# A change to a kernel

A Trainium2 kernel in Tile. Each change is traced through the code before it is run; then its result is given, and at the end why.

## The inputs

The reference program's inputs, by name, type and shape:

~~~text
L0_attn_hidden_states: float32 [8, 512, 256]
L0_attn_attention_mask: float32 [4, 256]
L0_attn_rel_embeddings: float32 [128, 256]
L0_attn_Wq: float32 [256, 256]
L0_attn_bq: float32 [256]
L0_attn_Wk: float32 [256, 256]
L0_attn_bk: float32 [256]
L0_attn_Wv: float32 [256, 256]
L0_attn_bv: float32 [256]
L0_attn_Wo: float32 [256, 256]
L0_attn_bo: float32 [256]
L0_attn_ln_scale: float32 [256]
L0_attn_ln_bias: float32 [256]
L0_ffn_W1: float32 [1024, 256]
L0_ffn_b1: float32 [1024]
L0_ffn_W2: float32 [256, 1024]
L0_ffn_b2: float32 [256]
L0_ffn_scale: float32 []
L1_attn_Wqkv: float32 [768, 256]
L1_attn_bqkv: float32 [768]
L1_attn_Wproj: float32 [256, 256]
L1_attn_bproj: float32 [256]
L1_ffn_router_weight: float32 [32, 256]
L1_ffn_router_bias: float32 [32]
L1_ffn_gate_w: float32 [32, 128, 256]
L1_ffn_up_w: float32 [32, 128, 256]
L1_ffn_down_w: float32 [32, 256, 128]
L1_ffn_shared_gate_w: float32 [256, 256]
L1_ffn_shared_up_w: float32 [256, 256]
L1_ffn_shared_down_w: float32 [256, 256]
~~~

## The kernel

This version passes the check below. Parts that the changes do not touch are left out, as marked.

~~~python
from collections import deque
from contextlib import ExitStack
from functools import partial
from itertools import cycle
import numpy as np
import concourse.bass as bass
import concourse.tile as tile
from concourse import mybir
from concourse._compat import with_exitstack
from concourse.masks import make_identity
F32 = mybir.dt.float32
I32 = mybir.dt.int32
# ... lines 13 to 16 left out
PSUM = bass.MemoryType.PSUM
DRAM = bass.MemoryType.DRAM
P = 128
B, S, H = 8, 512, 256
NT = S // P
# ... lines 22 to 102 left out
NE = 32
TOPK = 4
ROUTE_SCALE = 2.5
LOW = -3.0e38
NTOK = B * S
NB = B * NT
NS = NTOK * TOPK // P + NE
# ... lines 110 to 129 left out
        on = self.pattern[self.n % len(self.pattern)]
# ... lines 131 to 135 left out
def _transpose_rows(nc, psum, evac, outT, tiles, ident):
    n = len(tiles)
    for k in range(NK):
        pt = psum.tile([P, S], F32, tag="misc", name="pt")
        for i, t in enumerate(tiles):
            nc.tensor.transpose(pt[:, i * P : (i + 1) * P], t[:, k * P : (k + 1) * P], ident)
        evac(outT[:, k, :], pt[:, : n * P])
def _l0_attention(nc, tc, a, x, ident, mhalf, carry, prefetch):
    with ExitStack() as ctx:
# ... lines 145 to 149 left out
        ps_t = pool("a_pst", 2, space=PSUM)
# ... lines 151 to 164 left out
        def misc(name):
            if now < 0:
                return ps_t.tile([P, S], F32, tag="pst", name=name)
            return ps_m.tile([P, S], F32, tag="misc", name=name)
        def busy(n, w):
            idle = misc("idle")
            for _ in range(n):
                nc.tensor.matmul(idle, w[:, :P], w[:, :S], start=True, stop=True)
        def turn(b, k):
            pt = misc("pt")
            for t in range(NT):
                nc.tensor.transpose(pt[:, t * P : (t + 1) * P], xns[b % 3][:, t, k * P : (k + 1) * P], ident)
# ... lines 177 to 199 left out
        def projection(b, g):
            pqs = {}
            def half(w, n, scale, part):
                if part == 0:
# ... lines 204 to 215 left out
                for m in (n, n + 1):
                    nc.scalar.activation(sm[b, g][m], pqs[n], AF.Identity, bias=bias[:, m, g : g + 1], scale=scale)
            return [partial(half, wq, 0, -SCALE), partial(half, wk, 2, 1.0)]
        first = projection(0, 0)
        with tc.tile_pool(name="a_pos", bufs=1) as pp:
# ... lines 221 to 267 left out
            def products():
                for (w, name), e0 in (((wq, "bq"), HD), ((wk, "bk"), HD + 2)):
                    for n, f in enumerate(ends):
                        e = e0 + n
                        for part in (w[:, 0], w[:, 1], b_rows[name]):
                            prod = pp.tile([P, NH, HD], F32, tag="prod", name="prod", bufs=4)
                            nc.gpsimd.tensor_tensor(prod, part[:, :, :HD], f, ALU.mult)
                            nc.vector.tensor_reduce(
                                part[:, :, e : e + 1].rearrange("p h e -> p (h e)"), prod, AX.X, ALU.add
# ... lines 277 to 279 left out
            def bias_columns(n, name, e):
# ... lines 281 to 283 left out
                for g in range(NG):
                    c = NG * n + g
                    nc.tensor.matmul(
                        pb[:, c : c + 1],
                        row[:, 4 * g : 4 * g + 4, :].rearrange("p h e -> p (h e)"),
                        ident[:, 0:1],
# ... lines 290 to 292 left out
            with tc.manual_schedule():
# ... lines 294 to 321 left out
                for _ in range(3):
# ... lines 323 to 329 left out
                for _ in some:
# ... lines 331 to 347 left out
        steps = [(b, g, i, p) for b in range(B) for g in range(NG) for i in range(NT) for p in range(2)]
        wins, totals = {}, {}
        reads, adds = [], []
        cns = {b: [] for b in range(B)}
# ... lines 352 to 407 left out
        def products(n):
# ... lines 409 to 412 left out
            def part(side_, c0, c1):
# ... lines 414 to 418 left out
            parts = [partial(part, side_, c0, c1) for side_, c0, c1 in ((0, 0, cut), (1, cut, S)) if c0 < c1]
            return scs, parts
        def near_keys(n, j, sc):
            i = steps[n][2]
            lo, hi, c0, c1 = near(i)
            for m in range(lo, hi):
                nc.tensor.matmul(
                    sc[:, m * P : (m + 1) * P],
                    wins[n + 2 * (m - i)][1][:, j, (i - m + 1) * P : (i - m + 2) * P],
                    ident,
# ... lines 429 to 433 left out
        def weights(n, j, sc):
# ... lines 435 to 440 left out
            nc.scalar.activation(e, e, AF.Exp, bias=low, scale=-1.0, accum_out=totals[b, g // 2][:, i, r : r + 1])
            return e
        def turned(es):
            banks = [ps_t.tile([P, S], F32, tag="pst", name="et_ps") for _ in range(2)]
            for j, e in enumerate(es):
                for m in range(NT):
                    for f, bank in enumerate(banks):
                        rs, c = slice(64 * f, 64 * f + 64), (j * NT + m) * 64
                        nc.tensor.transpose(bank[:, c : c + 64], e[rs, m * P : (m + 1) * P], ident[rs, rs])
# ... lines 450 to 453 left out
        def weigh(n, ets, part):
            b, g, i, _ = steps[n]
            odd = g % 2 == 1
            for m in range(2 * part, 2 * part + 2):
# ... lines 458 to 466 left out
            if part == 0 or i < NT - 1 or not odd:
# ... lines 468 to 477 left out
        def divide(b, c, wide):
            spread = ps_m.tile([P, S], F32, tag="misc", name="spread")
            for i in range(NT):
                nc.tensor.transpose(spread[:, i * P : (i + 1) * P], wide[:, i, :], ident)
            nc.vector.tensor_tensor(c, c, spread, ALU.mult)
            cns[b].append(c)
        def finish(b):
            xn = xns[b % 3]
            stats = []
            def out(t, bank, pool):
                po = bank("po")
                for g in range(NC):
                    nc.tensor.matmul(
                        po[:, :H], cns[b][g][:, t * P : (t + 1) * P], wo[:, g, :], start=g == 0, stop=g == NC - 1
                    )
                nc.vector.tensor_tensor(xn[:, t, :], xn[:, t, :], po[:, :H], ALU.add)
# ... lines 494 to 503 left out
        plan, quotients = {}, {b: deque() for b in range(B)}
# ... lines 505 to 507 left out
        for b in range(B):
# ... lines 509 to 513 left out
            if b + 1 == B:
                rest.extend(done)
                continue
# ... lines 517 to 521 left out
        with tc.manual_schedule():
# ... lines 523 to 531 left out
            for now in range(len(steps) + 3):
# ... lines 533 to 557 left out
                if n % 2 and len(ets) >= 4:
                    four = [ets.popleft() for _ in range(4)]
# ... lines 560 to 570 left out
class _FFN:
    def __init__(self, nc, tc, a, x, ident, mhalf, carry, dram, rows):
        self.nc, self.tc, self.a, self.x, self.ident, self.mhalf = nc, tc, a, x, ident, mhalf
# ... lines 574 to 577 left out
        self.scale = carry.tile([P, 1], F32, tag="scale", name="scale")
        self.token_rows = [dram.tile([16, H], F32, tag=f"token_rows{n}", name=f"token_rows{n}") for n in range(2)]
        self.xn, self.xnT, self.stats, self.w = {}, {}, {}, {}
    def constants(self, *_):
# ... lines 582 to 584 left out
        nc.sync.dma_start(self.scale, a["lora_scale"].partition_broadcast(P))
    def load(self, *_):
# ... lines 587 to 589 left out
    def load2(self, *_):
# ... lines 591 to 615 left out
    def even_rows(self, b, half, pool, tag):
        even = pool.tile([P, 4, H], F32, tag=tag, name="even")
        rows = self.token_rows[b % 2].rearrange("(i two) c -> two i c", two=2)[0]
        self.nc.sync.dma_start(even, rows[4 * half : 4 * half + 4].partition_broadcast(P))
        return even
    def spread_first(self, *_):
# ... lines 622 to 627 left out
    def turn(self, b, k, bank, pool):
# ... lines 629 to 633 left out
        for t in range(NT):
            nc.tensor.transpose(pt[:, t * P : (t + 1) * P], self.xn[b][:, t, k * P : (k + 1) * P], self.ident)
        self.evac(xnT[:, k, :], pt)
        if k == NK - 1:
            self.odd = self.carry.tile([P, NK, 8], F32, tag="odd", name="odd", bufs=2)
            nc.vector.tensor_scalar(self.odd, xnT[:, :, 2:17:2], self.scale, None, ALU.mult)
# ... lines 640 to 658 left out
    def run(self, rest, after):
        nc, tc, x, rows = self.nc, self.tc, self.x, self.rows
        with ExitStack() as ctx:
# ... lines 662 to 679 left out
            def output(b, t):
                po = ps_o.tile([P, S], F32, tag="pso", name="po")
                for f in range(NF):
                    nc.tensor.matmul(
                        po[:, :H], hT[:, f, t * P : (t + 1) * P], self.w[b][2][:, f, :], start=f == 0, stop=f == NF - 1
                    )
                nc.vector.tensor_tensor(x[b][:, t, :], x[b][:, t, :], po[:, :H], ALU.add)
            def fill(n):
                part = slice(n * NS // B, (n + 1) * NS // B)
                to = rows.rearrange("(s p) c -> p s c", p=P)[:, part]
                filled.append(nc.sync.dma_start(to, empty.unsqueeze(1).to_broadcast([P, NS // B, ROW])))
# ... lines 691 to 697 left out
            with tc.manual_schedule():
# ... lines 699 to 703 left out
                for b in range(B):
                    hT = sb.tile([P, NF, S], F32, tag="hT", name="hT")
                    for f in range(NF):
# ... lines 707 to 712 left out
                        if b == B - 1:
# ... lines 714 to 721 left out
                            continue
# ... lines 723 to 728 left out
                        elif f == 7 and b == B - 2:
# ... lines 730 to 732 left out
                    for t in range(NT):
                        output(b, t)
                        if b + 1 < B:
# ... lines 736 to 739 left out
def _halves(x, u):
    h, p = divmod(u, B // 2)
    return [x[2 * p + r][:, 2 * h + t, :] for r in range(2) for t in range(2)]
class _L1Inputs:
# ... lines 744 to 758 left out
    def measure(self, u):
        self.stats[u] = _batch_norm_stats(self.nc, self.wp, _halves(self.x, u), 1e-5, self.mhalf)
# ... lines 761 to 765 left out
    def norm(self, u):
        rstd, shift = self.stats.pop(u)
        xl = self.xl[u] = self.wp.tile([P, NT, H], F32, tag="xl", name="xl")
        for t, rows in enumerate(_halves(self.x, u)):
            self.nc.scalar.activation(
                xl[:, t, :], rows, AF.Identity, bias=shift[:, t : t + 1], scale=rstd[:, t : t + 1]
            )
def _l1(nc, tc, a, x, out, ident, mhalf, rows, results, filled, inputs, early):
    U = B
    seen = lambda u: 4 if u % 4 < 2 else 8
    with ExitStack() as ctx:
# ... lines 777 to 784 left out
        ps_o = banks.enter_context(tc.tile_pool(name="m_pso", bufs=1, space=PSUM))
        vec = nc.vector
        shares = early.tile([P, NB, TOPK], F32, tag="shares", name="shares")
# ... lines 788 to 809 left out
        rb, before, earlier, pages, through = (
            consts[n] for n in ("router_bias", "before", "earlier", "pages", "through")
        )
        dest = wp.tile([P, NB, TOPK], I32, tag="dest", name="dest")
# ... lines 814 to 819 left out
        pay = wp.tile([P, NT, TOPK, ROW], F32, tag="pay", name="pay")
# ... lines 821 to 833 left out
        def scatter(group, to, index, source, last):
            ins = nc.gpsimd.indirect_dma_start(
                to, bass.IndirectOffsetOnAxis(ap=index, axis=0), source, None, bounds_check=last
# ... lines 837 to 845 left out
        waiting = deque()
        def busy(n):
            idle = quick("idle")
            for _ in range(n):
# ... lines 850 to 855 left out
        prods, sums, sc, softs, values, turned = {}, {}, {}, {}, {}, {}
# ... lines 857 to 864 left out
        def turn1(u, c):
# ... lines 866 to 868 left out
            for t in range(NT):
                nc.tensor.transpose(pt[:, t * P : (t + 1) * P], inputs.xl[u][:, t, c * P : (c + 1) * P], ident)
# ... lines 871 to 898 left out
        def multiplied(u, m):
            n, r = of_row(u, m)
            p = prods[u, m] = ap.tile([P, NK, 2, S // 2], F32, tag="prod", name="prod", bufs=5)
            two = lambda w: w.rearrange("p c (r s) -> p c r s", r=2)
            vec.tensor_tensor(
                p, two(q[u]), two(k[n])[:, :, r, :].unsqueeze(2).to_broadcast([P, NK, 2, S // 2]), ALU.mult
            )
        def summed(u, g):
# ... lines 907 to 917 left out
            sums[u, g] = ap.tile([P, S], F32, tag="sum", name="sum")
            nc.scalar.copy(sums[u, g], ps)
        def scored(u, g):
# ... lines 921 to 923 left out
            for t in range(NT):
                nc.tensor.transpose(pt[:, t * P : (t + 1) * P], sums[u, g][:, t * P : (t + 1) * P], ident)
# ... lines 926 to 929 left out
        def softmax1(u):
# ... lines 931 to 934 left out
            nc.scalar.activation(s, s, AF.Exp, scale=HD**-0.5)
# ... lines 936 to 951 left out
        def gathered(u, m):
            if m == 0:
                turned[u] = [ps_o.tile([P, S], F32, tag=f"pso{c}", name=f"ao{c}") for c in range(NK)]
            w, last = values.pop((u, m)), m == seen(u) - 1
            for c, ps in enumerate(turned[u]):
                for t in range(NT):
                    nc.tensor.matmul(
                        ps[:, t * P : (t + 1) * P],
                        w[:, t, c * P : (c + 1) * P],
                        ident,
                        start=m == 0 and t == 0,
                        stop=last,
# ... lines 964 to 966 left out
            if last:
# ... lines 968 to 974 left out
        def biased(u):
            for r in range(2):
                two = two_tiles(u, r)
                vec.tensor_tensor(two, two, inputs.bproj.unsqueeze(1).to_broadcast([P, 2, H]), ALU.add)
        def projected(u, r):
            po = slow("po")
            for j in range(2):
                t = 2 * r + j
                for c in range(NK):
                    nc.tensor.matmul(
                        po[:, j * H : (j + 1) * H],
# ... lines 986 to 990 left out
            two = two_tiles(u, r).rearrange("p t c -> p (t c)")
            vec.tensor_tensor(two, two, po, ALU.add)
        xn, xT, stats, hids, chosen, scores_of, mores, tabs, ranked, tops = {}, {}, {}, {}, {}, {}, {}, {}, {}, {}
        def measure2(u):
            stats[u] = _batch_norm_stats(nc, sb, _halves(x, u), 1e-5, mhalf)
        def norm2(u):
# ... lines 997 to 1000 left out
            for t, part in enumerate(_halves(x, u)):
                if u + 1 == U and t % 2:
                    _normalize(vec, xn[u][:, t, :], part, mv, rstd, t)
                    continue
                nc.scalar.activation(
                    xn[u][:, t, :], part, AF.Identity, bias=shift[:, t : t + 1], scale=rstd[:, t : t + 1]
# ... lines 1007 to 1009 left out
        def turn2(u):
            xT[u] = (sb if u + 1 < U else keep).tile([P, NK, S], F32, tag="xT", name="xT", bufs=1)
            for c in range(NK):
                pt = quick("pt2")
                for t in range(NT):
                    nc.tensor.transpose(pt[:, t * P : (t + 1) * P], xn[u][:, t, c * P : (c + 1) * P], ident)
# ... lines 1016 to 1033 left out
        def route(u):
# ... lines 1035 to 1046 left out
            same = sb.tile([P, NT, 4, 4], F32, tag="same", name="same", bufs=1)
# ... lines 1048 to 1072 left out
            vec.memset(top[:, :, TOPK:], LOW)
# ... lines 1074 to 1121 left out
        def send(u):
# ... lines 1123 to 1126 left out
            if u + 1 < U:
                for i in range(4):
                    nc.tensor.matmul(
                        by[:, i, :], tab[:, i : i + 1].to_broadcast([NE, P]), ident[:NE, :NE], start=True, stop=True
                    )
            else:
                own = sb.tile([NE, 4, NE], F32, tag="own", name="own", bufs=1)
                vec.tensor_tensor(
                    own,
                    ident[:NE, :NE].unsqueeze(1).to_broadcast([NE, 4, NE]),
# ... lines 1137 to 1154 left out
            slot = sb.tile([P, NT, TOPK], I32, tag="slot", name="slot")
            vec.tensor_scalar(slot, top[:, :, :TOPK], 1.0, None, ALU.subtract)
            for i in range(TOPK):
# ... lines 1158 to 1163 left out
            eq = sb.tile([P, NT, TOPK, NE], F32, tag="eq", name="eq", bufs=1)
            vec.tensor_tensor(
                eq,
                key.unsqueeze(2).to_broadcast([P, NT, TOPK, NE]),
                top[:, :, :TOPK].unsqueeze(3).to_broadcast([P, NT, TOPK, NE]),
                ALU.is_equal,
            )
            vec.tensor_tensor(eq, eq, w.unsqueeze(2).to_broadcast([P, NT, TOPK, NE]), ALU.mult)
            weight = sb.tile([P, NT, TOPK], F32, tag="weight", name="weight", bufs=1)
            vec.tensor_reduce(weight, eq, AX.X, ALU.add)
            vec.scalar_tensor_tensor(
                shares[:, NT * u : NT * u + NT, :], weight, ROUTE_SCALE, share.unsqueeze(2).to_broadcast([P, NT, TOPK]),
                ALU.mult, ALU.mult,
            )
        def hidden(u, half):
            gate, up, _ = shared[half]
# ... lines 1180 to 1193 left out
        def add_shared(u, r):
            po = slow("pos")
            for j in range(2):
                t = 2 * r + j
                for i in range(2):
                    nc.tensor.matmul(
                        po[:, j * H : (j + 1) * H],
# ... lines 1201 to 1206 left out
            two = two_tiles(u, r).rearrange("p t c -> p (t c)")
            vec.tensor_tensor(two, two, po, ALU.add)
        def experts():
            far = sb.tile([P, 2, B * NE], F32, tag="eq", name="far", bufs=1)
            vec.tensor_tensor(
                far,
                pages.unsqueeze(2).to_broadcast([P, 2, B * NE]),
                bounds.rearrange("p b e -> p (b e)").unsqueeze(1).to_broadcast([P, 2, B * NE]),
# ... lines 1215 to 1219 left out
            for c, width in enumerate((P, NS - P)):
                nc.tensor.matmul(
                    ps[:, c * P : c * P + width],
                    index[:, c : c + 1].to_broadcast([P, P]),
                    ident[:, :width],
# ... lines 1225 to 1230 left out
        def doubts():
            top = tops[U - 1]
            inside = sb.tile([P, 2, NT * TOPK], F32, tag="inside", name="inside", bufs=1)
            for i, limit in enumerate((AHEAD_OF, AHEAD_OF + NAHEAD)):
                vec.tensor_scalar(
                    inside[:, i, :].rearrange("p (t k) -> p t k", k=TOPK), top[:, :, :TOPK], float(P * limit), None, ALU.is_gt
# ... lines 1237 to 1250 left out
        def pace():
            for _ in range(min(2, len(waiting))):
# ... lines 1253 to 1266 left out
        def do(word):
            name, _, of = word.partition(":")
# ... lines 1269 to 1277 left out
                do(word)
        attention.close()
        keep = pool("m_keep", 1)
        store = keep.tile([P, NE, 3 * H], F32, tag="store", name="store")
        for e in range(0, NE, 4):
            nc.sync.dma_start(store[:, e : e + 4, :], a["experts"][e : e + 4].rearrange("e p c -> p e c"))
        number = keep.tile([P, NS], I32, tag="number", name="number")
        used = keep.tile([P, 2], I32, tag="used", name="used")
        with tc.manual_schedule():
            for word in ORDER[1].split():
                do(word)
        banks.close()
        ps_r = pool("m_psr", 2, space=PSUM)
        ps_t = pool("m_pst", 2, space=PSUM)
        ps_e = pool("m_pse", 2, space=PSUM)
        ps_y = pool("m_psy", 2, space=PSUM)
        def lent(width, *tiles):
            flat = [t.rearrange("p a c -> p (a c)") if len(t.shape) == 3 else t for t in tiles]
            return cycle([f[:, c : c + width] for f in flat for c in range(0, f.shape[1] - width + 1, width)])
        lends = {
            "r": lent(ROW, inputs.xl[U - 1], xn[U - 1]),
            "rT": lent(H, xT[U - 1]),
            "acte": lent(P, acts),
            "hide": cycle([inputs.xl[U - 1][:, NT - 1, P:], xn[U - 1][:, NT - 1, P:]]),
            "hidT": lent(P, inputs.bproj),
            "y": lent(H, inputs.wqkv, inputs.wproj),
        }
        sizes = {"r": (ROW, TILES + 3), "rT": (H, 3), "acte": (P, 3), "hide": (P, 3), "hidT": (P, 3), "y": (H, 8)}
        tp = None
        def room(name):
            if tp is None:
                return next(lends[name])
            width, bufs = sizes[name]
            return tp.tile([P, width], F32, tag=name, name=name, bufs=bufs)
        def fetch(s, sent=None):
            r = room("r")
            ins = nc.sync.dma_start(r, rows[s * P : (s + 1) * P, :])
            if sent:
                tc.declare_no_dep(ins.ins, group="rows", keep=[o.ins for o in sent], reason="later rows go to other pages")
                after(ins, sent)
            else:
                after(ins, scattered["rows"][-16:])
            return r
        def numbers(s):
            _, found = nc.values_load_multi_w_load_instructions(
                number[0:1, s : s + 8],
                [mybir.EngineType.PE],
                min_val=0,
                max_val=NE - 1,
                skip_runtime_bounds_check_because="all but the bits of an expert's number are masked out",
            )
            return dict(enumerate(found, s))
        def spread(r):
            pt = ps_r.tile([P, S], F32, tag="psr", name="ptr")
            for k in range(NK):
                nc.tensor.transpose(pt[:, k * P : (k + 1) * P], r[:, k * P : (k + 1) * P], ident)
            rT = room("rT")
            nc.vector.tensor_copy(rT, pt[:, :H])
            return rT
        def expert_hidden(w, rT):
            pg = ps_e.tile([P, S], F32, tag="pse", name="pge")
            for k in range(NK):
                nc.tensor.matmul(
                    pg[:, :H], rT[:, k * P : (k + 1) * P], w[:, k * H : (k + 1) * H], start=k == 0, stop=k == NK - 1
                )
            act = room("acte")
            nc.scalar.activation(act, pg[:, :P], AF.Silu)
            hid = room("hide")
            nc.vector.tensor_tensor(hid, act, pg[:, P : 2 * P], ALU.mult)
            return hid
        def turned_hidden(hid):
            pt = ps_t.tile([P, S], F32, tag="pst", name="pth")
            nc.tensor.transpose(pt[:, :P], hid, ident)
            hidT = room("hidT")
            nc.vector.tensor_copy(hidT, pt[:, :P])
            return hidT
        def result(w, to, hid):
            po = ps_y.tile([P, S], F32, tag="psy", name="poe")
            nc.tensor.matmul(po[:, :H], hid, w[:, 2 * H :], start=True, stop=True)
            y = room("y")
# ... lines 1358 to 1367 stand in the diff
            )
            if sent:
                tc.declare_no_dep(
                    ins.ins, group="results", keep=[o.ins for o in sent], reason="later rows are none of its"
                )
                tc.add_to_no_dep_group("gathers", ins.ins)
                after(ins, sent)
        def add(u, t, part):
            w, x_t = z[u, t], _halves(x, u)[t]
            if t == 0 and part == 0:
                sums_of[u] = tp.tile([P, NT, H], F32, tag="sums", name="sums", bufs=3)
            to = sums_of[u][:, t, :]
            nc.vector.scalar_tensor_tensor(
                to, w[:, part, :], shares[:, NT * u + t, part : part + 1], to if part else x_t, ALU.mult, ALU.add
            )
        def put(u, t, queue=nc.sync):
            h, p = divmod(u, 4)
            to = out.rearrange("b (t p) c -> b p t c", p=P)
            if isinstance(t, tuple):
                (r,) = t
# ... lines 1388 to 1403 stand in the diff
        def pages_of(order, each=lambda q: None, sent=None):
            n, tiles, rTs, made, hidTs, to = len(order), {}, {}, {}, {}, {}
            lead = min(TILES if tp else 6, n)
            for q in range(lead):
                tiles[q] = fetch(order[q], sent)
            for q in range(-3, n):
                if 0 <= q < n - lead:
                    tiles[q + lead] = fetch(order[q + lead], sent)
                if q + 3 < n:
                    rTs[q + 3] = spread(tiles[q + 3])
                    to[q + 3] = tiles[q + 3][:, H : H + 1]
                    if sent:
                        nc.vector.tensor_copy(aims[:, q + 3 : q + 4].bitcast(I32), to[q + 3].bitcast(I32))
                        to[q + 3] = aims[:, q + 3 : q + 4]
                if 0 <= q + 2 < n:
                    if order[q + 2] % 8 == 0:
                        which.update(numbers(order[q + 2]))
                    made[q + 2] = expert_hidden(weights(order[q + 2]), rTs.pop(q + 2))
                if 0 <= q + 1 < n:
                    hidTs[q + 1] = turned_hidden(made.pop(q + 1))
                if q >= 0:
                    result(weights(order[q]), to.pop(q), hidTs.pop(q))
                    each(q)
        first_pages = list(range(AHEAD_OF, AHEAD_OF + NAHEAD))
        others = [s for s in range(SURE) if s not in first_pages]
        finished = [0]
        def between(q):
            for f in beside.pop(q, []):
                f()
            reached = (others[q + 1] if q + 1 < len(others) else SURE) - 1
            while finished[0] < B - 1 and NE + S * TOPK // P * finished[0] - 1 <= reached:
                finish(finished[0], q, finished[0] == B - 2)
                finished[0] += 1
        def rest(s):
            with tc.If(filled_rows > s * P):
                with tc.manual_schedule():
                    pages_of(range(s, s + 8))
                if s + 8 < NS:
                    rest(s + 8)
        _, (filled_rows, unready) = nc.values_load_multi_w_load_instructions(
            used[0:1, 0:2],
            [
                mybir.EngineType.PE,
                mybir.EngineType.DVE,
                mybir.EngineType.Activation,
                mybir.EngineType.Pool,
                mybir.EngineType.SP,
            ],
            min_val=0,
            max_val=NS * P,
            skip_runtime_bounds_check_because="the rows of the pages in use",
        )
        def summed_up(u, t):
            for part in range(TOPK):
                add(u, t, part)
            put(u, t, nc.scalar)
        with tc.manual_schedule():
            pages_of(first_pages, sent=scattered["rows"][-32:-16])
        routing.close()
        tp = pool("m_t", 2)
        with tc.manual_schedule():
            pages_of(others, between)
            for s in sorted(beside):
                for f in beside[s]:
                    f()
        with tc.If(unready > 0):
            with tc.manual_schedule():
                pages_of(first_pages)
# ... lines 1472 to 1486 stand in the diff
    keep = ctx.enter_context(tc.tile_pool(name="keep", bufs=1))
    x = []
    for b in range(B):
        x.append(keep.tile([P, NT, H], F32, tag=f"x{b}", name=f"x{b}"))
    nc.scalar.dma_start(x[0], a["x"][0].rearrange("(t p) c -> p t c", p=P))
    ident = keep.tile([P, P], F32, tag="ident", name="ident")
    make_identity(nc, ident)
    mhalf = keep.tile([P, 8], F32, tag="mhalf", name="mhalf")
    nc.gpsimd.memset(mhalf, -0.5)
    dram = ctx.enter_context(tc.tile_pool(name="sorted", bufs=1, space=DRAM))
    rows = dram.tile([NS * P, ROW], F32, tag="rows", name="rows")
    results = dram.tile([(NTOK * TOPK + NS * P), H], F32, tag="results", name="results")
    with ExitStack() as carried:
        carry = carried.enter_context(tc.tile_pool(name="carry", bufs=1))
        ffn = _FFN(nc, tc, a, x, ident, mhalf, carry, dram, rows)
        rest = _l0_attention(nc, tc, a, x, ident, mhalf, carry, ffn.prefetch())
        with tc.tile_pool(name="early", bufs=1, side="right") as early:
            inputs = _L1Inputs(nc, tc, a, x, mhalf, early)
            filled = ffn.run(rest, inputs)
            carried.close()
            _l1(nc, tc, a, x, out, ident, mhalf, rows, results, filled, inputs, early)
def _buckets(r):
    d = np.abs(r)
    d = np.where(d < 32, 31, d)
    far = np.ceil(np.log(d / 32) / np.log(127 / 32) * 31 - 1e-6) + 32
    return np.where(d <= 32, d, far * np.sign(r)).astype(np.int64)
def _constants():
    onehot = np.zeros((2, P, W), np.float32)
    j = np.arange(W - 1)
    for t, r in enumerate((127 - j, j - 127)):
        place = 64 - _buckets(-r) if t else 64 + _buckets(r)
        onehot[t, np.clip(place, 0, 127), j] += 1.0
        onehot[t, np.where(r > 0, 127, 0), j] -= 1.0
    m = np.arange(P)
    tail = np.zeros((P, 2), np.float32)
    for e, t, value in ((HD, 0, 1.0), (HD + 1, 0, -1.0), (HD + 2, 1, -SCALE), (HD + 3, 1, SCALE)):
        tail[m % 32 == e, t] = value
    i = np.arange(4)
    heads = np.zeros((P, NK, 32), np.float32)
    for k in range(NK):
        heads[m, k, NH // NK * k + m // HD] = 1.0
    tiles = np.arange(NB).reshape(B // 2, 2, 2, 2).transpose(2, 0, 1, 3).reshape(NB)
    before = (i[None, :] < i[:, None]).astype(np.float32).reshape(16)
    return {
        "onehot": onehot,
        "tail": tail,
        "later": np.tril(np.ones((P, P), np.float32), -1),
        "before": before,
        "heads": heads,
        "through": (P * np.minimum(NE + S * TOPK // P * np.arange(B), SURE)).astype(np.float32),
        "pages": (P * (m[:, None] + P * np.arange(2))).astype(np.float32),
        "earlier": np.triu(np.ones((P, P), np.float32), 1),
        "dest": (
            (P * tiles[None, :, None] + m[:, None, None]) * TOPK + np.arange(TOPK)
        ).astype(np.int32),
        "spare": (NTOK * TOPK + P * np.arange(NS)[None, :] + m[:, None]).astype(np.int32),
    }
def _spread(w):
    out = np.zeros((*w.shape[:-1], NH, 32), w.dtype)
    out[..., :HD] = w.reshape(*w.shape[:-1], NH, HD)
    return out.reshape(*w.shape[:-1], NH * 32)
def _odd_last(w):
    return w.reshape(-1, NC, 2, H // NG).transpose(0, 2, 1, 3).reshape(w.shape)
def _experts(gate, up, down):
    first = np.concatenate([gate, up], axis=1).transpose(0, 2, 1).reshape(NE, NK, P, H).transpose(0, 2, 1, 3)
    return np.concatenate([first.reshape(NE, P, NK * H), down.transpose(0, 2, 1)], axis=2)
def _layout(v):
    return {
        "x": v["L0_attn_hidden_states"],
        "wq_pad": _spread(v["L0_attn_Wq"]),
        "wk_pad": _spread(v["L0_attn_Wk"]),
        "wv": _odd_last(v["L0_attn_Wv"]),
        "wo_rows": v["L0_attn_Wo"].reshape(NC, 2, 4, HD, H).transpose(0, 2, 1, 3, 4).reshape(H, H),
        "bq_pad": _spread(v["L0_attn_bq"]),
        "bk_pad": _spread(v["L0_attn_bk"]),
        "bv": _odd_last(v["L0_attn_bv"]),
        "bo": v["L0_attn_bo"],
        "ln_scale": v["L0_attn_ln_scale"],
        "ln_bias": v["L0_attn_ln_bias"],
        "relT": v["L0_attn_rel_embeddings"].T,
# ... lines 1567 to 1583 left out
def kernel(**inputs):
# ... lines 1585 to 1592 left out
    out = nc.dram_tensor("out", (B, S, H), F32, kind="ExternalOutput").ap()
# ... lines 1594 to 1597 left out
~~~

## The check

Each version is built for the chip and then run in the instruction-level simulator with its race detector on. The run must end, and the outputs must be finite and agree with the reference within bounds. A version can fail by a data race, a semaphore race, a deadlock, NaN or inf, wrong values, a read of memory that it has not written, or a refusal by the build. The simulator fills memory that was never written with NaN and refuses most reads of bytes that still belong to an earlier tile. Tile gives a tile its slot at its first write; tiles of one tag take their slots in the order in which the code first writes them, while other ready work may be reordered; a deadlock over slots is found when the kernel is built.

## Change 1, to the kernel above

~~~diff
--- before.py
+++ after.py
@@ -1358,10 +1358,11 @@
             nc.scalar.copy(y, po[:, :H])
             scatter("results", results, to.bitcast(U32), y, NTOK * TOPK + NS * P - 1)
         z, sums_of = {}, {}
-        def gather(u, t, sent):
+        def gather(u, t, sent, again=False):
             h, p = divmod(u, 4)
             i = NT * (2 * p + t // 2) + 2 * h + t % 2
-            z[u, t] = tp.tile([P, TOPK, H], F32, tag="z", name="z", bufs=5)
+            if not again:
+                z[u, t] = tp.tile([P, TOPK, H], F32, tag="z", name="z", bufs=5)
             ins = nc.sync.dma_start(
                 z[u, t].rearrange("p k c -> p (k c)"),
                 results[i * P * TOPK : (i + 1) * P * TOPK, :].rearrange("(p k) c -> p (k c)", k=TOPK),
@@ -1388,16 +1389,18 @@
                 nc.sync.dma_start(to[2 * p + r, :, 2 * h : 2 * h + 2, :], sums_of[u][:, 2 * r : 2 * r + 2, :])
             else:
                 queue.dma_start(to[2 * p + t // 2, :, 2 * h + t % 2, :], sums_of[u][:, t, :])
-        beside = {}
+        beside, held_back = {}, [(B - 2, t) for t in (2, 3)]
         def finish(b, q, last):
             sent = scattered["results"][-16:]
             for t in range(NT):
                 beside.setdefault(q + 2 + t if last else q + 3 + 3 * t, []).append(partial(gather, b, t, sent))
+                if (b, t) in held_back:
+                    continue
                 for part in range(TOPK):
                     beside.setdefault(q + 5 + 2 * t + part // 2 if last else q + 8 + 3 * t + part, []).append(
                         partial(add, b, t, part)
                     )
-            for r in range(2):
+            for r in range(1 if last else 2):
                 beside.setdefault(q + 9 + 4 * r if last else q + 22 + r, []).append(partial(put, b, (r,)))
         weights = lambda s: store[:, bass.ds(which[s], 1), :].rearrange("p e c -> p (e c)")
         which = {}
@@ -1472,15 +1475,47 @@
             rest(SURE)
             with tc.manual_schedule():
                 for u in range(B - 1):
+                    first_sums = sums_of[u]
                     for t in range(NT):
-                        gather(u, t, None)
-                    for t in range(NT):
-                        summed_up(u, t)
+                        if (u, t) in held_back:
+                            gather(u, t, None, again=True)
+                        else:
+                            gather(u, t, None)
+                            summed_up(u, t)
+                    sums_of[u] = first_sums
         with tc.manual_schedule():
-            for t in range(NT):
-                gather(B - 1, t, None)
-            for t in range(NT):
-                summed_up(B - 1, t)
+            last = B - 1
+            scaled = {}
+            for t in (2, 3):
+                for pair in range(2):
+                    two = x[0][:, 2 * (t - 2) + pair, :]
+                    for j in range(2):
+                        d = scaled[t, 2 * pair + j] = two[:, j * P : (j + 1) * P]
+                        nc.scalar.activation(
+                            d, ident, AF.Copy, scale=shares[:, NT * last + t, 2 * pair + j : 2 * pair + j + 1]
+                        )
+            warm_up = ps_t.tile([P, S], F32, tag="pst", name="warm_up")
+            for _ in range(26):
+                nc.tensor.matmul(warm_up[:, :H], ident, store[:, 0, :H], start=True, stop=True)
+            for t in (2, 0, 3):
+                gather(last, t, None)
+            summed_up(*held_back[0])
+            gather(last, 1, None)
+            summed_up(*held_back[1])
+            po = ps_y.tile([P, S], F32, tag="psy", name="pol")
+            for t in (2, 3):
+                for k in range(TOPK):
+                    nc.tensor.matmul(
+                        po[:, (t - 2) * H : (t - 1) * H], scaled[t, k], z[last, t][:, k, :],
+                        start=k == 0, stop=k == TOPK - 1,
+                    )
+            for t in (0, 1):
+                summed_up(last, t)
+            for t in (2, 3):
+                nc.vector.tensor_tensor(
+                    sums_of[last][:, t, :], po[:, (t - 2) * H : (t - 1) * H], _halves(x, last)[t], ALU.add
+                )
+            put(last, (1,))
 @with_exitstack
 def decoder_kernel(ctx: ExitStack, tc: tile.TileContext, a: dict, out: bass.AP):
     nc = tc.nc
~~~

### Trace

Step 1, the hunks in order.
- Hunk 1: `gather` gets `again`; when true it reuses the tile already in `z[u, t]` (tag "z", 5 slots) as DMA destination.
- Hunk 2: `held_back = [(6, 2), (6, 3)]`; `finish` still gathers those two but schedules no adds, and for `last` only `put(6, (0,))`.
- Hunk 3, in `tc.If(unready > 0)`: one gather and one sum at a time; (6,2) and (6,3) are only regathered; `sums_of[u]` is restored afterwards.
- Hunk 4, the tail: eight diagonals written into `x[0]` by ScalarE, 26 warm-up matmuls into a "pst" bank, gathers of u=7 in the order 2, 0, 3, 1, deferred sums of (6,2) and (6,3), eight matmuls into one "psy" bank, two VectorE adds, and one put for r=1.

Step 2, coverage of b=6. `finish` is called with `finished[0] == B - 2`, so `last` is true exactly for b=6, and `held_back` names only b=6. Adds for t=0 go at q+5 and q+6, for t=1 at q+7 and q+8; the put for r=0 at q+9 covers `sums_of[6][:, 0:2, :]`. Rows t=2 and 3 are added and put by `summed_up(*held_back[0])` and `[1]` in the tail. For t=2, `put` writes `to[2p + 1, :, 2h]`, and for t=3 `to[2p + 1, :, 2h + 1]`, which are the two tiles that r=1 would have written. Nothing of out is dropped or doubled on the path without the If.

Step 3, which sums tile is written? `add` makes a tile only when `t == 0 and part == 0`. In the tail, `add(6, 2, 0)` finds `sums_of[6]`. At trace time the If body has run for u=6 and rebound it: `first_sums = sums_of[u]`, a new tile at t=0, t=1 into the new one, then `sums_of[u] = first_sums`. The tail therefore names the tile made before the If, which exists whether the branch is taken or not. Without the restore the tail would address a tile that only the branch allocates; that line closes it. Part 0 reads `x_t` and parts 1 to 3 read `to`, so columns 2 and 3 are written before being read.

Step 4, slots of "sums" (3). Across the If, the first tile of u=6 stays live. Inside, u=0 to 6 make seven tiles over the other two slots; each is finished by its four puts before the next-but-one needs its slot. Afterwards `sums_of[7]` is first written by `add(7, 0, 0)`, needing one slot while 6 may still be draining. It never needs a fourth, and the puts on the ScalarE queue wait for VectorE adds that come earlier.

Step 5, slots of "z" (5). Could holding two tiles starve someone?
- Beside: (6,0) to (6,3) are the last four gathers, and (5,3) is the most that can overlap them late; nothing new is allocated after (6,3) in that region.
- If: two slots held, three free. First trip gathers (0,0), sums it; middle trip (3,2) likewise; last trip allocates (6,1), then regathers (6,2) and (6,3) into their own tiles. There are 26 new tiles, each of whose readers is traced directly after its gather.
- Tail: (6,2), (6,3), then (7,2), (7,0), (7,3): five. `summed_up(6, 2)` is traced before `gather(last, 1, None)`, so the fourth new tile takes the slot of (6,2). That release needs VectorE adds whose operands are already fetched; it does not wait on (7,1).
Had all four gathers come before the sum, the sixth tile would have waited on a later reader. The order 2, 0, 3, sum, 1 avoids it. This rests on slots being given from a free pool, which is how Tile describes itself.

Step 6, data in the held tiles. On the untaken path `gather(b, t, sent)` filled them with the same ordering as before the change. On the taken path `again=True` with `sent=None` skips the no-dependency declaration, so the regather follows the scatters of `rest` and `pages_of(first_pages)`. It is a second write to a tracked tile, and the read comes after the If. The release of the tile follows its last accessor in the tail.

Step 7, overwriting `x[0]`. The index `2 * (t - 2) + pair` gives 0, 1 for t=2 and 2, 3 for t=3, so all four rows of x[0] go. Who still needs x[0]? `_halves(x, u)` reads x[2p] and x[2p+1] with p = u mod 4; x[0] belongs to u=0 and u=4. Their last reads are adds traced in `beside` or in the If, both earlier, so the ScalarE writes wait on VectorE through tracked dependencies. The tail reads x[5] for u=6 and x[6], x[7] for u=7. No later reader sees diagonals in place of residuals.

Step 8, operands of the diagonals. `two[:, j*P:(j+1)*P]` is [128, 128], as is `ident`; for k=0..3 the slices are distinct halves of two rows. Scale is a [P, 1] fp32 column, `shares[:, 28 + t, k]`, the column `add` would use. The Trainium skill's ScalarE page allows a per-partition pointer for scale. `AF.Copy` with a default bias is legal by the printed uses of the engine; the skill says only that Copy has its own operand handling, so a small doubt stays about the builder. Result: row p of the diagonal is share[p] at column p.

Step 9, the matmuls. lhsT is a symmetric diagonal, rhs `z[7, t][:, k, :]` is [128, 256], output `po[:, 0:256]` or `po[:, 256:512]`, one 2 KiB bank. The order is t=2 k=0..3, then t=3 k=0..3. The start at t=3, k=0 clears the written-bits of the whole bank, as the skill's PSUM page says; does this ruin t=2? Its group has already had k=3, and only bits are cleared, not data, so columns 0 to 255 keep their sum. The t=3 columns overwrite and then accumulate. The VectorE reads are traced after all eight matmuls, and Tile keeps two engines apart in a bank. Each final add has one PSUM and one SBUF input.

Step 10, the warm-up. `warm_up` comes from the second `ps_t`, two banks; 26 matmuls on TensorE, each with `start=True`, read ident and `store[:, 0, :H]`, loaded by the experts' DMAs. It is never read, so nothing waits on it except its release.

Step 11, names. The tail makes `two`, `d`, `po` and `last` locals of `_l1` and rebinds `k`. `multiplied` reads `k[n]` by closure, but every `do(word)` call is finished by then, so the rebinding hurts nothing. `gathered`, `finish` and `scatter` have their own `last`, and `projected` its own `po`.

Step 12, the last output. `summed_up(last, 0)` creates `sums_of[7]`, then t=1, then columns 2 and 3, then `put(last, (1,))` takes `sums_of[7][:, 2:4, :]` to batch 7. TensorE's wait for z(7,3) involves only work traced earlier, so no engine order closes a cycle.

Step 13, weighing. No fault was found. The riskiest access is the read of z(6,2) and z(6,3) after the If; it is closed by `gather(u, t, None, again=True)`, together with `sums_of[u] = first_sums` for the destination. Remaining doubts are the slots held across the conditional and the Copy scale. The forecast is a pass.

Verdict before the run: it passes the check (chance of passing: 87 in 100).

### Result

The version deadlocked.

~~~text
DeadlockException: Deadlock detected!
Tile sums_27901 (needed by I-27013, BassTileConditionalBlock from kernel.py::1472) is waiting for a slot of tag 'sums' (without tag= or offset=, a tile's tag is its name) of pool 'm_t' (bufs=3); only 1 of that tag's slots is held (by sums_26962), but this control-flow block can't start until as many are free as its body uses.
If the tiles on a line above must be live at the same time, raise bufs= for their tag or give some of them another tag.
  line 1629, in kernel: with tile.TileContext(nc) as tc:
~~~

## Trying a fix

The message says that the block at line 1472, `with tc.If(unready > 0):`, starts only once as many "sums" slots are free as its body uses, while sums_26962 holds one of three. The body makes seven tiles for u=0 to 6. The held one is `sums_of[6]`, kept past the If by `sums_of[u] = first_sums` for the tail. Only rows 0 and 1 are put before the If, so the tail can have a tile of its own. The same slip stands in "z": (6,2) and (6,3) hold two of five slots, while the body makes 26. They carry fetched data, so they get a tag that the body never allocates from. Two "held", four "z" and two "sums" slots keep the former total of eight equal tiles.

~~~diff
--- before.py
+++ after.py
@@ -1363,5 +1363,6 @@
             i = NT * (2 * p + t // 2) + 2 * h + t % 2
             if not again:
-                z[u, t] = tp.tile([P, TOPK, H], F32, tag="z", name="z", bufs=5)
+                tag, bufs = ("held", 2) if (u, t) in held_back else ("z", 4)
+                z[u, t] = tp.tile([P, TOPK, H], F32, tag=tag, name=tag, bufs=bufs)
             ins = nc.sync.dma_start(
                 z[u, t].rearrange("p k c -> p (k c)"),
@@ -1377,5 +1378,5 @@
             w, x_t = z[u, t], _halves(x, u)[t]
             if t == 0 and part == 0:
-                sums_of[u] = tp.tile([P, NT, H], F32, tag="sums", name="sums", bufs=3)
+                sums_of[u] = tp.tile([P, NT, H], F32, tag="sums", name="sums", bufs=2)
             to = sums_of[u][:, t, :]
             nc.vector.scalar_tensor_tensor(
@@ -1476,5 +1477,4 @@
             with tc.manual_schedule():
                 for u in range(B - 1):
-                    first_sums = sums_of[u]
                     for t in range(NT):
                         if (u, t) in held_back:
@@ -1483,5 +1483,4 @@
                             gather(u, t, None)
                             summed_up(u, t)
-                    sums_of[u] = first_sums
         with tc.manual_schedule():
             last = B - 1
@@ -1500,4 +1499,5 @@
             for t in (2, 0, 3):
                 gather(last, t, None)
+            sums_of[B - 2] = tp.tile([P, NT, H], F32, tag="sums", name="sums", bufs=2)
             summed_up(*held_back[0])
             gather(last, 1, None)
~~~

No "sums" or "z" tile now lives across the If, and the tail's four gathers of u=7 fit four "z" slots. Tile bytes stay equal. The new risk is the smaller counts: with batches finishing about sixteen pages apart, and eight where the early pages are skipped, four gathers and two sums suffice in traced order. Those distances rest on left-out constants. A pass is likely. Chance of passing: 82 in 100.

The patched version passed the check.

The run confirms that the "sums" wait is gone; the patched version was not run on a chip. The patch cures the fault for the check. "The same slip stands in "z"" is not borne out: the message lists only 'sums'. The tag "z" goes from five slots to four and "sums" from three to two. That the lower counts suffice was a guess that rested on left-out constants; the run shows only that they pass the check.

## Why change 1 failed

The deciding rule is in the message: where a tag's held slots belong to tiles that the body does not use, a control-flow block starts only when as many slots of that tag are free as its body uses, so slots are not handed to it one by one. How the builder counts that use is not printed.

In the kernel before the change, the adds and puts of u=6 were all placed before the block, so no sums tile had to live across it. The patched version restores that for "sums": the tail's rows 2 and 3 of u=6 go to a tile first written after the block.

On a chip. The build stops while the instructions are being ordered, so no program exists and nothing reaches a chip.

The trace in hindsight. Step 4 went wrong. It saw that "the first tile of u=6 stays live" and that "u=0 to 6 make seven tiles over the other two slots", then let those tiles take slots one after another as if the body ran inside the surrounding schedule. It assumed without checking that a conditional block can begin with part of its slots free. Its words "each is finished by its four puts" are also untrue for u=6, whose tile in the body gets only two puts, since (6,2) and (6,3) are only regathered there.

Step 5 rests on the same assumption for "z": two held, 26 new tiles, five slots. The message does not name that tag, and the reason given does not establish the conclusion. The patched version moves the two held tiles to a tag of their own, so its run does not settle whether the move was needed.

Step 3 was right about the restored name, but did not carry the tile's longer life into the slot count at the block. Step 13 ranked the slots held across the conditional as a remaining doubt and still forecast a pass.

Step 8 called `AF.Copy` "legal by the printed uses of the engine", but the printed activation calls of the kernel use only `AF.Identity`, `AF.Exp` and `AF.Silu`. The reason was unsupported; the patched version keeps the `AF.Copy` calls and passes the check.

To carry over. When a change keeps a tile that the body does not use live across a `tc.If` or another control-flow block whose body makes tiles of the same tag, count the slots the body uses as free all at once at the block's start, beside the held one. Do not count them as handed over trip by trip.
